# A change to a kernel

A Trainium2 kernel in raw Bass. Each change is traced through the code before it is run; then its result is given, and at the end why.

## The inputs

From the reference program:

~~~python
kernel_name = 'mk_adaln_attn_ffn_d1_seqx_r8_e46ab3'
~~~

The reference program's inputs, by name, type and shape:

~~~text
x: float32 [32, 32, 512]
itok_B_0_15: int32 [32]
L0_cond_weights: float32 [16, 32, 32]
L0_attn_wq: float32 [512, 4096]
L0_attn_wk: float32 [512, 1024]
L0_attn_wv: float32 [512, 1024]
L0_attn_wo: float32 [4096, 512]
L0_cond2_weights: float32 [16, 32, 32]
L0_ffn_qweight: float32 [512, 512]
L0_ffn_weight_scale: float32 []
L0_ffn_bias: float32 [512]
~~~

## The kernel

This version passes the check below. Parts that the changes do not touch are left out, as marked.

~~~python
from contextlib import ExitStack
import numpy as np
import concourse.bass as bass
from concourse import mybir
F32 = mybir.dt.float32
F32R = mybir.dt.float32r
BF16 = mybir.dt.bfloat16
I32 = mybir.dt.int32
ALU = mybir.AluOpType
ACT = mybir.ActivationFunctionType
AX_X = mybir.AxisListType.X
P = 128
BATCH, T, HID = 32, 32, 512
HEADS, KV, HD = 32, 8, 128
CONDS = 16
REP = HEADS // KV
ROWS = BATCH * T
TILES = ROWS // P
BPT = P // T
KC = HID // P
HALF = ROWS // 2
TPU = TILES // 2
BPU = HALF // T
ITEMS = 1 + REP
SCALE = 1.0 / float(np.sqrt(HD))
MASKED = -1.0e30
FP8_MAX = 448.0
EXP_BITS = 0x7F800000
HALF_BIT = 0x00400000
SHIFT = float(2 ** 20)
LEAST = 1.5 * 2.0 ** 14
C_COS, C_SIN, C_SVAL, C_CSEL, C_BLOCK, C_IDENT, C_TRI, C_ONE = 0, 32, 64, 68, 100, 104, 232, 360
C_WIDTH = C_ONE + P
V_LATE = 2
ITEM_BANK = [0, 1, 2, 0, 1]
def constant_table():
    theta, factor, hi_ff, lo_ff, orig_max = 500000.0, 8.0, 4.0, 1.0, 1024
    inv = 1.0 / theta ** (np.arange(0, HD, 2, dtype=np.float64) / HD)
    wavelen = 2.0 * np.pi / inv
    low_wl, high_wl = orig_max / lo_ff, orig_max / hi_ff
# ... lines 41 to 58 left out
def build(nc, x, itok, cond_w, wq, wk, wv, wo, cond2_w, qweight, w_scale, bias, consts, out):
    with ExitStack() as ctx:
        def sb(name, shape, dt=F32):
            return ctx.enter_context(nc.sbuf_tensor(name, shape, dt))
        def sem(name):
            return ctx.enter_context(nc.semaphore(name))
# ... lines 65 to 68 left out
        xacc = sb("xacc", [P, TILES, HID])
        hT_hi = sb("hT_hi", [P, KC, ROWS], F32R)
        hT_lo = sb("hT_lo", [P, KC, ROWS], F32R)
        v_all = sb("v_all", [P, TILES, KV * HD])
# ... lines 73 to 85 left out
        q_cos = [sb(f"q_cos{i}", [P, HALF]) for i in range(2)]
        q_swap = [sb(f"q_swap{i}", [P, HALF]) for i in range(2)]
        s_nat = sb("s_nat", [P, TPU * REP, T])
        s_exp = sb("s_exp", [P, TPU * REP, T])
        p_tr = sb("p_tr", [P, TPU * REP, T])
# ... lines 91 to 101 left out
        wT = sb("wT", [P, KC, HID], BF16)
        wsc = sb("wsc", [P, 1])
        y_max = sb("y_max", [P, TILES])
        f_max = sb("f_max", [P, TILES])
        col = sb("col", [P, 12])
        row = sb("row", [1, 4])
        ones_r = sb("ones_r", [1, P], F32R)
        bank = [ctx.enter_context(nc.psum_tensor(f"bank{i}", [P, 512], F32)) for i in range(8)]
# ... lines 110 to 123 left out
        qk_hi_done, qk_lo_done, wo_hi_done, wo_lo_done = (sem(n) for n in ("qk_hi_done", "qk_lo_done", "wo_hi_done", "wo_lo_done"))
        proj_mm, swap_done, rope_mul, rope_done = sem("proj_mm"), sem("swap_done"), sem("rope_mul"), sem("rope_done")
        scores_mm, soft_step, exp_done = sem("scores_mm"), sem("soft_step"), sem("exp_done")
        p_hi_done, p_lo_done, v_hi_done, v_lo_done = (sem(n) for n in ("p_hi_done", "p_lo_done", "v_hi_done", "v_lo_done"))
        pv_mm, o_hi_done, o_lo_done, wo_mm, acc_done = (sem(n) for n in ("pv_mm", "o_hi_done", "o_lo_done", "wo_mm", "acc_done"))
        y_mm, y_copied, y_amax, tail_mm, tail_vec = (sem(n) for n in ("y_mm", "y_copied", "y_amax", "tail_mm", "tail_vec"))
        y_scaled, y8_step, bias_step, bias_done, bias_hi_done = (sem(n) for n in ("y_scaled", "y8_step", "bias_step", "bias_done", "bias_hi_done"))
        f_mm, f_amax, f_kept, f_step, f_div_done, f_clip, f_clip_pool, result = (
            sem(n) for n in ("f_mm", "f_amax", "f_kept", "f_step", "f_div_done", "f_clip", "f_clip_pool", "result"))
        x_rows = x.rearrange("(j b) c h -> j (b c) h", b=BPT)
        out_rows = out.rearrange("(j b) c h -> j (b c) h", b=BPT)
        wq_v = wq.rearrange("(c p) n -> p c n", p=P)
        wk_v = wk.rearrange("(c p) n -> p c n", p=P)
        wv_v = wv.rearrange("(c p) n -> p c n", p=P)
        wo_v = wo.rearrange("(h p) n -> p h n", p=P)
# ... lines 139 to 146 left out
        flat = lambda a: a[:].rearrange("p a t -> p (a t)")
# ... lines 148 to 154 left out
        w8 = lambda c: q_cos[c // 2][:].bitcast(BF16)[:, (c % 2) * HID:(c % 2 + 1) * HID]
        y8 = q_rot[:].bitcast(BF16).rearrange("p h (a n) -> p (h a) n", a=2)
        bias_row = raw_k[0:1].rearrange("p c n -> p (c n)")
        bias_sc = k_rot[0:1, :]
        bias_hi = wk_hi[0:1].rearrange("p c n -> p (c n)")
        bias_lo = wk_lo[0:1].rearrange("p c n -> p (c n)")
        f_div = [q_cos[0][:], q_cos[1][:], q_swap[0][:], q_swap[1][:]]
        f_keep = v_all[:, 0, 0:HID]
        by_t = lambda a: a.rearrange("p (b t) -> p b t", t=T)
        y_t = lambda t: (raw_q if t < TPU else raw_o)[:, t % TPU, :]
        tmp_scaled = [s_nat[:].rearrange("p a t -> p (a t)"), s_exp[:].rearrange("p a t -> p (a t)")]
        tmp_sum = p_tr[:].rearrange("p a t -> p (a t)")
        def select_pair(eng, i):
            eq_b = tok_eq[:, :, 2 * i * BPT:2 * (i + 1) * BPT].unsqueeze(3).broadcast_to([P, 4, 2 * BPT, T])
            return eng.tensor_tensor(selector[i], eq_b, csel_b, ALU.mult)
        block = ctx.enter_context(nc.Block())
        @block.sync
        def _(sp):
            sp.dma_start(tok_i[:], itok.unsqueeze(0).broadcast_to([P, BATCH])).then_inc(dma_cond, 16)
            sp.dma_start(wcond[:, :, 0:T], cond_v).then_inc(dma_cond, 16)
            sp.dma_start(wcond[:, :, T:2 * T], cond2_v).then_inc(dma_cond, 16)
            sp.dma_start(cst[:], consts).then_inc(dma_const, 16)
            sp.dma_start(wsc[:], w_scale.broadcast_to([P, 1])).then_inc(dma_cond, 16)
            for t in range(0, TILES, 2):
                sp.dma_start(xacc[:, t:t + 2, :], x_rows[t:t + 2].rearrange("t p h -> p t h")).then_inc(dma_x[t // 2], 16)
                if t == 2:
                    sp.dma_start(raw_o[:], wv_v[:, :, 0:512]).then_inc(dma_wv, 16)
            sp.wait_ge(dma_wv, 16)
            sp.dma_start(raw_q[:], wv_v[:, :, 512:1024]).then_inc(dma_wv, 16)
            sp.dma_start(raw_k[:], wk_v[:, :, 0:HD]).then_inc(dma_qk, 16)
            sp.dma_start(q_rot[:], qw_v).then_inc(dma_ffn, 16)
            def load_weights(g):
                if isinstance(g, int) and g == 0:
                    sp.wait_ge(wv_lo_done, 2 * KC)
                else:
                    sp.wait_ge(qk_lo_done, g * ITEMS)
                    sp.dma_start(raw_k[:], wk_v[:, :, bass.ds(g * HD, HD)]).then_inc(dma_qk, 16)
                sp.dma_start(raw_q[:], wq_v[:, :, bass.ds(g * REP * HD, REP * HD)]).then_inc(dma_qk, 16)
                if not (isinstance(g, int) and g == 0):
                    sp.wait_ge(wo_lo_done, g * REP)
                sp.dma_start(raw_o[:], wo_v[:, bass.ds(g * REP, REP), :]).then_inc(dma_o, 16)
            load_weights(0)
            with sp.Fori(1, KV) as g:
                load_weights(g)
            sp.wait_ge(qk_lo_done, KV * ITEMS)
            sp.dma_start(bias_row, bias.unsqueeze(0)).then_inc(dma_ffn, 16)
            for t in range(TILES):
                sp.wait_ge(result, t + 1)
                sp.dma_start(out_rows[t], xacc[:, t, :]).then_inc(dma_out, 16)
            sp.wait_ge(dma_out, 16 * TILES)
        @block.gpsimd
        def _(pool):
            pool.memset(ones_r[:].bitcast(F32), 1.0)
            pool.memset(pb_hi[:].bitcast(F32), 0.0)
            pool.memset(pb_lo[:].bitcast(F32), 0.0).then_inc(const_done, 1)
            def qk_lo(g):
                for k in range(ITEMS):
                    pool.wait_ge(qk_hi_done, g * ITEMS + k + 1)
                    raw, hi, lo = ((raw_k[:], wk_hi[:], wk_lo[:]) if k == 0 else
                                   (w[:, :, (k - 1) * HD:k * HD] for w in (raw_q, wq_hi, wq_lo)))
                    pool.tensor_tensor(lo, raw, hi.bitcast(F32), ALU.subtract).then_inc(qk_lo_done, 1)
            def wo_lo_split(g, heads):
                for h in heads:
                    pool.wait_ge(wo_hi_done, g * REP + h + 1)
                    pool.tensor_tensor(wo_lo[:, h, :], raw_o[:, h, :], wo_hi[:, h, :].bitcast(F32),
                                       ALU.subtract).then_inc(wo_lo_done, 1)
            def v_low(g, r):
                u = 2 * g + r
                pool.wait_ge(v_hi_done, u + 1)
                pool.tensor_tensor(v_lo[:], v_all[:, r * TPU:(r + 1) * TPU, bass.ds(g * HD, HD)],
                                   v_hi[:].bitcast(F32), ALU.subtract).then_inc(v_lo_done, 1)
            def rope_add(g, r, k):
                n = 2 * ITEMS * g + ITEMS * r + k
                b = (ITEMS * r + k) % 2
                pool.wait_ge(rope_mul, n + 1)
                if not (isinstance(g, int) and 2 * g + r == 0):
                    pool.wait_ge(scores_mm, 2 * g + r)
                else:
                    pool.wait_ge(wT_done, 1)
                dst = k_rot[:] if k == 0 else q_rot[:, k - 1, :]
                pool.tensor_tensor(dst, q_cos[b][:], q_swap[b][:], ALU.add).then_inc(rope_done, 1)
            pool.wait_ge(tok_step, 2)
            for i in (0, 2):
                select_pair(pool, i).then_inc(sel_lhs_pool, 1)
            for c in range(2 * KC):
                raw, hi, lo = ((raw_o, wo_hi, wo_lo) if c < KC else (raw_q, o_hi, o_lo))
                pool.wait_ge(wv_hi_done, c + 1)
                pool.tensor_tensor(lo[:, c % KC, :], raw[:, c % KC, :], hi[:, c % KC, :].bitcast(F32),
                                   ALU.subtract).then_inc(wv_lo_done, 1)
            qk_lo(0)
            wo_lo_split(0, range(REP))
            def stage(cur, split_wo=None, split_qk=None):
                if split_wo is not None:
                    wo_lo_split(split_wo, range(0, 2))
                rope_add(*cur, 0)
                if split_wo is not None:
                    wo_lo_split(split_wo, range(2, 4))
                for k in range(1, ITEMS):
                    rope_add(*cur, k)
                if split_qk is not None:
                    qk_lo(split_qk)
                v_low(*cur)
            stage((0, 0))
            stage((0, 1), split_qk=1)
            with pool.Fori(1, KV - 1) as g:
                stage((g, 0))
                stage((g, 1), split_wo=g, split_qk=g + 1)
            stage((KV - 1, 0))
            stage((KV - 1, 1), split_wo=KV - 1)
            for t in range(0, TILES, 2):
                pool.wait_ge(f_div_done, t + 1)
                pool.tensor_scalar(f_div[t % 4], f_div[t % 4], FP8_MAX, -FP8_MAX, ALU.min, ALU.max).then_inc(f_clip_pool, 1)
        @block.scalar
        def _(act):
            act.wait_ge(dma_const, 16)
            act.activation(ident_bf[:], ident, ACT.Copy).then_inc(const_done, 1)
            act.activation(tri_bf[:], cst[:, C_TRI:C_TRI + P], ACT.Copy).then_inc(const_done, 1)
            act.activation(pos_bf[:], cst[:, C_IDENT:C_IDENT + T].unsqueeze(1).broadcast_to([P, TPU * REP, T]),
                           ACT.Copy).then_inc(const_done, 1)
            def h_high(t):
                act.wait_ge(h_mm, t + 1)
                act.activation(hT_hi[:, :, t * P:(t + 1) * P], q_ps[t % 3][:].rearrange("p (c r) -> p c r", c=KC),
                               ACT.Copy).then_inc(h_hi_done, 1)
            def wv_high(c):
                raw, hi = (raw_o, wo_hi) if c < KC else (raw_q, o_hi)
                act.wait_ge(dma_wv, 16 if c < KC else 32)
                act.activation(hi[:, c % KC, :], raw[:, c % KC, :], ACT.Copy).then_inc(wv_hi_done, 1)
            for c in range(KC):
                wv_high(c)
# ... lines 284 to 287 left out
            for c in range(KC):
                act.wait_ge(dma_ffn, 16)
                if c >= 2:
                    act.wait_ge(w8_step, 3 * (c - 1))
                act.activation(tmp_scaled[c % 2], q_rot[:, c, :], ACT.Copy, scale=SHIFT).then_inc(w8_scaled, 1)
            def qk_high(g, items):
                act.wait_ge(dma_qk, 32 * (g + 1))
                for k in items:
                    if not (isinstance(g, int) and g == 0):
                        act.wait_ge(proj_mm, 2 * ITEMS * g - ITEMS + k + 1)
                    raw, hi = ((raw_k[:], wk_hi[:]) if k == 0 else
                               (w[:, :, (k - 1) * HD:k * HD] for w in (raw_q, wq_hi)))
                    act.activation(hi, raw, ACT.Copy).then_inc(qk_hi_done, 1)
            def wo_high(g, heads):
                act.wait_ge(dma_o, 16 * (g + 1))
                if isinstance(g, int) and g == 0:
                    act.wait_ge(v_mm, TILES)
                else:
                    act.wait_ge(wo_mm, 2 * TPU * g)
                for h in heads:
                    act.activation(wo_hi[:, h, :], raw_o[:, h, :], ACT.Copy).then_inc(wo_hi_done, 1)
# ... lines 309 to 317 left out
            def v_high(g, r):
                u = 2 * g + r
                if not (isinstance(g, int) and u == 0):
                    act.wait_ge(pv_mm, TPU * u)
                else:
                    act.wait_ge(v_copied, 2 * TILES)
                act.activation(v_hi[:], v_all[:, r * TPU:(r + 1) * TPU, bass.ds(g * HD, HD)],
                               ACT.Copy).then_inc(v_hi_done, 1)
            def exponent(g, r):
                u = 2 * g + r
                act.wait_ge(soft_step, 7 * u + 3)
                act.activation(s_exp[:], s_nat[:], ACT.Exp, scale=SCALE).then_inc(exp_done, 1)
            def p_high(g, r):
                u = 2 * g + r
                act.wait_ge(soft_step, 7 * u + 7)
                if isinstance(g, int) and u == 0:
                    act.wait_ge(const_done, 4)
                else:
                    act.wait_ge(pv_mm, TPU * u)
                for b in range(BPT):
                    s = slice(T * b, T * b + T)
                    act.activation(pb_hi[s, :, b, :], p_tr[s, :, :], ACT.Copy).then_inc(p_hi_done, 1)
            def o_high(g, r, j):
                u = 2 * g + r
                act.wait_ge(pv_mm, TPU * u + j + 1)
                if not (isinstance(g, int) and u == 0):
                    act.wait_ge(wo_mm, TPU * u - TPU + j + 1)
                elif j == 0:
                    act.wait_ge(v_mm, 2 * TILES)
                act.activation(o_hi[:, j, :], o_ps[j % 2][:], ACT.Copy).then_inc(o_hi_done, 1)
            qk_high(0, range(ITEMS))
            wo_high(0, range(REP))
            def stage(cur, last, split_wo=None, split_qk=None):
                if split_wo is not None:
                    wo_high(split_wo, range(0, 2))
                swap(*cur, 0)
                if split_wo is not None:
                    wo_high(split_wo, range(2, 4))
                swap(*cur, 1)
                swap(*cur, 2)
                swap(*cur, 3)
                if last is not None:
                    o_high(*last, 0)
                    o_high(*last, 1)
                swap(*cur, 4)
                if split_qk is not None:
                    qk_high(split_qk, range(0, 2))
                if last is not None:
                    o_high(*last, 2)
                if split_qk is not None:
                    qk_high(split_qk, range(2, 4))
                if last is not None:
                    o_high(*last, 3)
                if split_qk is not None:
                    qk_high(split_qk, range(4, 5))
                v_high(*cur)
                exponent(*cur)
                p_high(*cur)
            stage((0, 0), None)
            stage((0, 1), (0, 0), split_qk=1)
            with act.Fori(1, KV - 1) as g:
                stage((g, 0), (g - 1, 1))
                stage((g, 1), (g, 0), split_wo=g, split_qk=g + 1)
            stage((KV - 1, 0), (KV - 2, 1))
            stage((KV - 1, 1), (KV - 1, 0), split_wo=KV - 1)
            def y_copy(t):
                act.wait_ge(y_mm, t + 1)
                if t == 0:
                    act.wait_ge(qk_lo_done, KV * ITEMS)
                    act.wait_ge(wo_lo_done, KV * REP)
                act.activation(y_t(t), q_ps[t % 3][:], ACT.Copy).then_inc(y_copied, 1)
            last = (KV - 1, 1)
            for t in range(TPU):
                y_copy(t)
            o_high(*last, 0)
            o_high(*last, 1)
            o_high(*last, 2)
            y_copy(TPU)
            o_high(*last, 3)
            for t in range(TPU + 1, TILES):
                y_copy(t)
            for t in range(TILES):
                if t == 0:
                    act.wait_ge(tail_vec, 4)
                elif t >= 2:
                    act.wait_ge(y8_step, 3 * (t - 1))
                act.activation(q_swap[t % 2][:], y_t(t), ACT.Copy, scale=col[:, 1:2]).then_inc(y_scaled, 1)
                if t == 0:
                    act.wait_ge(tail_vec, 5)
                act.activation(tmp_scaled[t % 2], y_t(t), ACT.Copy, scale=col[:, 2:3]).then_inc(y_scaled, 1)
                if t == 0:
                    act.wait_ge(bias_done, 1)
                    act.activation(bias_hi, bias_sc, ACT.Copy).then_inc(bias_hi_done, 1)
                if t == 4:
                    act.wait_ge(f_amax, 1)
                    act.activation(f_keep, bank[0][:], ACT.Copy).then_inc(f_kept, 1)
            act.wait_ge(tail_vec, 10)
            for t in range(TILES):
                if t >= 4:
                    act.wait_ge(result, t - 3)
                act.activation(f_div[t % 4], f_keep if t == 0 else bank[t][:], ACT.Copy,
                               scale=col[:, 9:10]).then_inc(f_div_done, 1)
        @block.tensor
        def _(pe):
            pe.wait_ge(wc_step, 5)
            for t in range(TILES):
                pe.wait_ge(sel_lhs if t // 2 % 2 else sel_lhs_pool, t // 4 + 1)
                for k in range(4):
                    for i in range(3):
# ... lines 427 to 429 left out
                if t % TPU == TPU - 1:
                    mm.then_inc(sel_mm, 1)
            for t in range(TILES):
                pe.wait_ge(wbd_done, 1 if t < TPU else 3)
                pe.wait_ge(dma_x[t // 2], 16)
                if t >= 3:
                    pe.wait_ge(h_lo_done, t - 2)
                for c in range(KC):
                    mm = pe.matmul(q_ps[t % 3][:, c * P:(c + 1) * P], xacc[:, t, c * P:(c + 1) * P],
                                   wbd1[t // TPU][:, t % TPU, :, :], start=True, stop=True)
                mm.then_inc(h_mm, 1)
            def three_pass(dst, pairs, first_wait=None):
                n = len(pairs)
                for i, ((l_hi, l_lo), (r_hi, r_lo)) in enumerate(pairs):
                    pe.matmul(dst, l_hi, r_hi, start=(i == 0), stop=False)
                    pe.matmul(dst, l_hi, r_lo, start=False, stop=False)
                    mm = pe.matmul(dst, l_lo, r_hi, start=False, stop=(i == n - 1))
                return mm
            def values(i):
                n, t = divmod(i, TILES)
                hi, lo = (wo_hi, wo_lo) if n == 0 else (o_hi, o_lo)
                if t == 0:
                    pe.wait_ge(wv_lo_done, KC * (n + 1))
                pe.wait_ge(h_lo_done, t + 1)
                if i >= 2:
                    pe.wait_ge(v_copied, i - 1)
                rows = slice(t * P, (t + 1) * P)
                three_pass(w_ps[i % 2][:], [((hT_hi[:, c, rows], hT_lo[:, c, rows]), (hi[:, c, :], lo[:, c, :]))
                                            for c in range(KC)]).then_inc(v_mm, 1)
# ... lines 459 to 470 left out
            def project(g, r, items):
                u = 2 * g + r
                zero = isinstance(g, int) and u == 0
                rows = slice(r * HALF, (r + 1) * HALF)
                for k in items:
                    n = 2 * ITEMS * g + ITEMS * r + k
                    if r == 0:
                        pe.wait_ge(qk_lo_done, g * ITEMS + k + 1)
                    if not zero:
                        pe.wait_ge(rope_mul, n - 2 if k in (0, 1) else (n - 4 if k == 2 else n - 2))
                    elif k >= 3:
                        pe.wait_ge(rope_mul, n - 2)
                    w = (wk_hi, wk_lo) if k == 0 else (wq_hi, wq_lo)
                    cols = slice(0, HD) if k == 0 else slice((k - 1) * HD, k * HD)
                    three_pass(q_ps[ITEM_BANK[k]][:],
                               [((w[0][:, c, cols], w[1][:, c, cols]), (hT_hi[:, c, rows], hT_lo[:, c, rows]))
                                for c in range(KC)]).then_inc(proj_mm, 1)
            def scores(g, r):
# ... lines 489 to 495 left out
                for j in range(TPU):
                    for b in range(BPT):
                        cols = slice((j * BPT + b) * T, (j * BPT + b + 1) * T)
                        mm = pe.matmul(s_ps[T * b:T * (b + 1), j * P:(j + 1) * P], k_rot[:, cols], q_rot[:, :, cols],
                                       start=False, stop=True, skip_group_check=True)
                mm.then_inc(scores_mm, 1)
            def attend(g, r, j):
                u = 2 * g + r
                if j == 0:
                    pe.wait_ge(p_lo_done, BPT * (u + 1))
                    pe.wait_ge(v_lo_done, u + 1)
                if not (isinstance(g, int) and u == 0 and j < 2):
                    pe.wait_ge(o_lo_done, TPU * u + j - 1)
                elif j == 0:
                    pe.wait_ge(wT_done, 1)
                heads = slice(j * REP, (j + 1) * REP)
                three_pass(o_ps[j % 2][:], [((v_hi[:, j, :], v_lo[:, j, :]),
                                             (pb_hi[:, heads, :, :], pb_lo[:, heads, :, :]))]).then_inc(pv_mm, 1)
            def project_out(g, r, j):
                u = 2 * g + r
                if j == 0:
                    pe.wait_ge(wo_lo_done, REP * (g + 1))
                pe.wait_ge(o_lo_done, TPU * u + j + 1)
                if not (isinstance(g, int) and u == 0 and j < 2):
                    pe.wait_ge(acc_done, TPU * u + j - 1)
                elif j == 0:
                    pe.wait_ge(v_copied, 2 * TILES)
                three_pass(w_ps[j % 2][:],
                           [((o_hi[:, j, h * P:(h + 1) * P], o_lo[:, j, h * P:(h + 1) * P]),
                             (wo_hi[:, h, :], wo_lo[:, h, :])) for h in range(REP)]).then_inc(wo_mm, 1)
            def stage(cur, last, late_values=()):
                project(*cur, range(ITEMS - 1 if last else ITEMS))
                for i in late_values:
                    values(i)
                if last is not None:
                    attend(*last, 0)
                    attend(*last, 1)
                    project(*cur, range(ITEMS - 1, ITEMS))
                    for j in range(2):
                        project_out(*last, j)
                        attend(*last, j + 2)
                scores(*cur)
                if last is not None:
                    project_out(*last, 2)
                    project_out(*last, 3)
            stage((0, 0), None, range(2 * TILES - V_LATE, 2 * TILES))
            stage((0, 1), (0, 0))
            with pe.Fori(1, KV) as g:
                stage((g, 0), (g - 1, 1))
                stage((g, 1), (g, 0))
            def mix2(t):
                pe.wait_ge(acc_done, TPU * 2 * (KV - 1) + t + 1)
                if t == 0:
                    pe.wait_ge(rope_mul, 2 * ITEMS * KV)
                if t >= 3:
                    pe.wait_ge(y_copied, t - 2)
                for c in range(KC):
                    mm = pe.matmul(q_ps[t % 3][:, c * P:(c + 1) * P], xacc[:, t, c * P:(c + 1) * P],
                                   wbd2[:, t, :, :], start=True, stop=True)
                mm.then_inc(y_mm, 1)
            last = (KV - 1, 1)
            for t in range(TPU):
                mix2(t)
            attend(*last, 0)
            attend(*last, 1)
            project_out(*last, 0)
            attend(*last, 2)
            project_out(*last, 1)
            mix2(TPU)
            attend(*last, 3)
            project_out(*last, 2)
            mix2(TPU + 1)
# ... lines 568 to 570 left out
            def spread_max(n):
                ps = s_ps if n == 0 else q_ps[0]
                pe.wait_ge(tail_vec, 5 * n + 1)
                if n == 1:
                    pe.wait_ge(f_kept, 1)
                pe.transpose(ps[0:1, 0:P], col[:, 4 * n:4 * n + 1], ident).then_inc(tail_mm, 1)
                pe.wait_ge(tail_vec, 5 * n + 2)
                pe.matmul(ps[:, P:P + 1], cst[0:1, C_ONE:C_ONE + P], row[0:1, n:n + 1],
                          start=True, stop=True).then_inc(tail_mm, 1)
            spread_max(0)
            for t in range(TILES):
                pe.wait_ge(y8_step, 3 * (t + 1))
                for c in range(KC):
                    pe.matmul(bank[t][:], y8[:, t, c * P:(c + 1) * P], wT[:, c, :], start=(c == 0), stop=False)
                if t == 0:
                    pe.wait_ge(bias_done, 2)
                pe.matmul(bank[t][:], ones_r[:], bias_hi, start=False, stop=False)
                pe.matmul(bank[t][:], ones_r[:], bias_lo, start=False, stop=True).then_inc(f_mm, 1)
            spread_max(1)
        @block.vector
        def _(dve):
            dve.wait_ge(dma_cond, 64)
            dve.wait_ge(dma_const, 16)
            dve.tensor_copy(tok_f[:], tok_i[:]).then_inc(tok_step, 1)
# ... lines 595 to 599 left out
            dve.wait_ge(wc_step, 1)
            dve.tensor_tensor(wc_rest, wcond, wc_part[0], ALU.subtract).then_inc(wc_step, 1)
            dve.wait_ge(wc_step, 2)
            dve.tensor_copy(wc_part[1], wc_rest).then_inc(wc_step, 1)
            dve.wait_ge(wc_step, 3)
            dve.tensor_tensor(wc_rest, wc_rest, wc_part[1], ALU.subtract).then_inc(wc_step, 1)
            dve.wait_ge(wc_step, 4)
            dve.tensor_copy(wc_part[2], wc_rest).then_inc(wc_step, 1)
# ... lines 608 to 610 left out
            for half in range(2):
                dve.wait_ge(sel_mm, half + 1)
                picked = sel_ps[half][:, 0:TPU * 64].rearrange("p (t w d) -> p t w d", w=2, d=T)
                for w, dst in enumerate((wbd1[half], wbd2[:, half * TPU:(half + 1) * TPU])):
                    dve.tensor_tensor(dst, picked[:, :, w, :].unsqueeze(2).broadcast_to([P, TPU, BPT, T]), block_b,
                                      ALU.mult).then_inc(wbd_done, 1)
            def h_low(t):
                dve.wait_ge(h_hi_done, t + 1)
                cols = slice(t * P, (t + 1) * P)
                dve.tensor_tensor(hT_lo[:, :, cols], q_ps[t % 3][:].rearrange("p (c r) -> p c r", c=KC),
                                  hT_hi[:, :, cols].bitcast(F32), ALU.subtract).then_inc(h_lo_done, 1)
            for t in range(TILES):
                h_low(t)
            def round_e4m3(dst, scaled, plain, total, done, n):
                dve.tensor_scalar(scaled.bitcast(I32), scaled.bitcast(I32), EXP_BITS, HALF_BIT,
                                  ALU.bitwise_and, ALU.bitwise_or).then_inc(done, 1)
                dve.wait_ge(done, 3 * n + 1)
                dve.scalar_tensor_tensor(out=total, in0=scaled, scalar=LEAST, in1=plain, op0=ALU.max,
                                         op1=ALU.add).then_inc(done, 1)
                dve.wait_ge(done, 3 * n + 2)
                dve.scalar_tensor_tensor(out=dst, in0=scaled, scalar=LEAST, in1=total, op0=ALU.max,
                                         op1=ALU.subtract).then_inc(done, 1)
            def v_copy(i):
                n, t = divmod(i, TILES)
                dve.wait_ge(v_mm, i + 1)
                dve.tensor_copy(v_all[:, t, n * 512:(n + 1) * 512], w_ps[i % 2][:]).then_inc(v_copied, 1)
# ... lines 637 to 648 left out
            def rope(g, r, k):
                n = 2 * ITEMS * g + ITEMS * r + k
                b = (ITEMS * r + k) % 2
                dve.wait_ge(swap_done, n + 1)
                if not (isinstance(g, int) and 2 * g + r == 0 and k < 2):
                    dve.wait_ge(rope_done, n - 1)
                dve.tensor_tensor(by_t(q_swap[b][:]), by_t(q_swap[b][:]), sin_b, ALU.mult)
                dve.tensor_tensor(by_t(q_cos[b][:]), by_t(q_ps[ITEM_BANK[k]][:]), cos_b,
                                  ALU.mult).then_inc(rope_mul, 1)
# ... lines 658 to 683 left out
            def p_low(g, r):
                u = 2 * g + r
                for b in range(BPT):
                    s = slice(T * b, T * b + T)
                    dve.wait_ge(p_hi_done, BPT * u + b + 1)
                    if b == 0 and not (isinstance(g, int) and u == 0):
                        dve.wait_ge(pv_mm, TPU * u)
                    dve.tensor_tensor(pb_lo[s, :, b, :], p_tr[s, :, :], pb_hi[s, :, b, :].bitcast(F32),
                                      ALU.subtract).then_inc(p_lo_done, 1)
            def o_low(g, r, j):
                u = 2 * g + r
                dve.wait_ge(o_hi_done, TPU * u + j + 1)
                dve.tensor_tensor(o_lo[:, j, :], o_ps[j % 2][:], o_hi[:, j, :].bitcast(F32),
                                  ALU.subtract).then_inc(o_lo_done, 1)
            def accumulate(g, r, j):
                u = 2 * g + r
                tile = r * TPU + j
                dve.wait_ge(wo_mm, TPU * u + j + 1)
                if not (isinstance(g, int) and g == 0):
                    dve.wait_ge(acc_done, TPU * u - TPU)
                dve.tensor_tensor(xacc[:, tile, :], xacc[:, tile, :], w_ps[j % 2][:], ALU.add).then_inc(acc_done, 1)
            def stage(cur, last, late_values=()):
                for k in range(4):
                    rope(*cur, k)
                if last is not None:
                    o_low(*last, 0)
                    o_low(*last, 1)
                rope(*cur, 4)
                for i in late_values:
                    v_copy(i)
                if last is not None:
                    accumulate(*last, 0)
                    o_low(*last, 2)
                    accumulate(*last, 1)
                    o_low(*last, 3)
                for step in range(3):
                    soft(*cur, step)
                if last is not None:
                    accumulate(*last, 2)
                for step in range(3, 7):
                    soft(*cur, step)
                if last is not None:
                    accumulate(*last, 3)
                p_low(*cur)
            stage((0, 0), None, range(2 * TILES - V_LATE, 2 * TILES))
            stage((0, 1), (0, 0))
            with dve.Fori(1, KV) as g:
                stage((g, 0), (g - 1, 1))
                stage((g, 1), (g, 0))
            def y_largest(t):
                dve.wait_ge(y_copied, t + 1)
                dve.tensor_reduce(y_max[:, t:t + 1], y_t(t), AX_X, ALU.max,
                                  apply_absolute_value=True).then_inc(y_amax, 1)
            last = (KV - 1, 1)
            for t in range(TPU):
                y_largest(t)
            o_low(*last, 0)
            o_low(*last, 1)
            accumulate(*last, 0)
            o_low(*last, 2)
            accumulate(*last, 1)
            o_low(*last, 3)
            y_largest(TPU)
            accumulate(*last, 2)
            y_largest(TPU + 1)
# ... lines 749 to 751 left out
            def spread_largest(n, per_tile, ready):
                ps = s_ps if n == 0 else q_ps[0]
                dve.wait_ge(ready, TILES)
                dve.tensor_reduce(col[:, 4 * n:4 * n + 1], per_tile[:], AX_X, ALU.max).then_inc(tail_vec, 1)
                dve.wait_ge(tail_mm, 2 * n + 1)
                dve.tensor_reduce(row[0:1, n:n + 1], ps[0:1, 0:P], AX_X, ALU.max).then_inc(tail_vec, 1)
                dve.wait_ge(tail_mm, 2 * n + 2)
                return ps[:, P:P + 1]
            amax = spread_largest(0, y_max, y_amax)
            dve.tensor_scalar(col[:, 3:4], amax, 1e-12, 1.0 / FP8_MAX, ALU.max, ALU.mult).then_inc(tail_vec, 1)
            dve.wait_ge(tail_vec, 3)
            dve.reciprocal(col[:, 1:2], col[:, 3:4]).then_inc(tail_vec, 1)
            dve.wait_ge(tail_vec, 4)
            dve.tensor_scalar(col[:, 2:3], col[:, 1:2], SHIFT, None, ALU.mult).then_inc(tail_vec, 1)
            dve.tensor_scalar(col[:, 8:9], col[:, 3:4], wsc[:, 0:1], None, ALU.mult).then_inc(bias_step, 1)
            dve.wait_ge(bias_step, 1)
            dve.reciprocal(col[0:1, 10:11], col[0:1, 8:9]).then_inc(bias_step, 1)
            dve.wait_ge(bias_step, 2)
            dve.wait_ge(dma_ffn, 32)
            dve.tensor_scalar(bias_sc, bias_row, col[0:1, 10:11], None, ALU.mult).then_inc(bias_done, 1)
            def f_largest(t):
                dve.wait_ge(f_mm, t + 1)
                dve.tensor_reduce(f_max[:, t:t + 1], bank[t][:], AX_X, ALU.max,
                                  apply_absolute_value=True).then_inc(f_amax, 1)
            for t in range(TILES):
                dve.wait_ge(y_scaled, 2 * (t + 1))
                round_e4m3(y8[:, t, :], tmp_scaled[t % 2], q_swap[t % 2][:], tmp_sum, y8_step, t)
                if t == 0:
                    dve.wait_ge(bias_hi_done, 1)
                    dve.tensor_tensor(bias_lo, bias_sc, bias_hi.bitcast(F32), ALU.subtract).then_inc(bias_done, 1)
                if t >= 2:
                    f_largest(t - 2)
            f_largest(TILES - 2)
            f_largest(TILES - 1)
            amax = spread_largest(1, f_max, f_amax)
            dve.tensor_scalar(col[:, 5:6], amax, col[:, 8:9], 1e-12, ALU.mult, ALU.max).then_inc(tail_vec, 1)
            dve.wait_ge(tail_vec, 8)
            dve.tensor_scalar(col[:, 7:8], col[:, 5:6], 1.0 / FP8_MAX, None, ALU.mult).then_inc(tail_vec, 1)
            dve.wait_ge(tail_vec, 9)
            dve.reciprocal(col[:, 6:7], col[:, 7:8]).then_inc(f_step, 1)
            dve.wait_ge(f_step, 1)
            dve.tensor_scalar(col[:, 9:10], col[:, 6:7], col[:, 8:9], None, ALU.mult).then_inc(tail_vec, 1)
            for t in range(TILES):
                if t % 2:
                    dve.wait_ge(f_div_done, t + 1)
                    dve.tensor_scalar(f_div[t % 4], f_div[t % 4], FP8_MAX, -FP8_MAX, ALU.min, ALU.max).then_inc(f_clip, 1)
                    dve.wait_ge(f_clip, t // 2 + 1)
                else:
                    dve.wait_ge(f_clip_pool, t // 2 + 1)
                dve.scalar_tensor_tensor(out=xacc[:, t, :], in0=f_div[t % 4], scalar=col[:, 7:8], in1=xacc[:, t, :],
                                         op0=ALU.mult, op1=ALU.add).then_inc(result, 1)
_INS = ["x", "itok_B_0_15", "L0_cond_weights", "L0_attn_wq", "L0_attn_wk", "L0_attn_wv", "L0_attn_wo",
        "L0_cond2_weights", "L0_ffn_qweight", "L0_ffn_weight_scale", "L0_ffn_bias"]
def kernel(**inputs):
    import concourse.bacc as bacc
    from concourse.bass_utils import run_bass_kernel_spmd
    nc = bacc.Bacc("TRN2", target_bir_lowering=False, num_devices=1)
    arrays, args = {}, []
    for name in _INS:
        a = np.ascontiguousarray(inputs[name])
        if a.ndim == 0:
            a = a.reshape(1)
        arrays[f"in_{name}"] = a
    arrays["in_constants"] = constant_table()
    for name, a in arrays.items():
        args.append(nc.dram_tensor(name, a.shape, mybir.dt.from_np(a.dtype), kind="ExternalInput").ap())
    out = nc.dram_tensor("out_0", (BATCH, T, HID), F32, kind="ExternalOutput").ap()
    build(nc, *args, out)
    r = run_bass_kernel_spmd(nc, [arrays], core_ids=[0])
    return r.results[0]["out_0"]
~~~

## The check

Each version is built for the chip and then run in the instruction-level simulator with its race detector on. The run must end, and the outputs must be finite and agree with the reference within bounds. A version can fail by a data race, a semaphore race, a deadlock, NaN or inf, wrong values, a read of memory that it has not written, or a refusal by the build. The simulator fills memory that was never written with NaN and refuses most reads of bytes that still belong to an earlier tile.

## Change 1, to the kernel above

~~~diff
--- before.py
+++ after.py
@@ -31,7 +31,8 @@
 LEAST = 1.5 * 2.0 ** 14
 C_COS, C_SIN, C_SVAL, C_CSEL, C_BLOCK, C_IDENT, C_TRI, C_ONE = 0, 32, 64, 68, 100, 104, 232, 360
 C_WIDTH = C_ONE + P
-V_LATE = 2
+V_LATE = 4
+BY_POOL = (1, 3)
 ITEM_BANK = [0, 1, 2, 0, 1]
 def constant_table():
     theta, factor, hi_ff, lo_ff, orig_max = 500000.0, 8.0, 4.0, 1.0, 1024
@@ -127,9 +128,11 @@
         p_hi_done, p_lo_done, v_hi_done, v_lo_done = (sem(n) for n in ("p_hi_done", "p_lo_done", "v_hi_done", "v_lo_done"))
         pv_mm, o_hi_done, o_lo_done, wo_mm, acc_done = (sem(n) for n in ("pv_mm", "o_hi_done", "o_lo_done", "wo_mm", "acc_done"))
         y_mm, y_copied, y_amax, tail_mm, tail_vec = (sem(n) for n in ("y_mm", "y_copied", "y_amax", "tail_mm", "tail_vec"))
-        y_scaled, y8_step, bias_step, bias_done, bias_hi_done = (sem(n) for n in ("y_scaled", "y8_step", "bias_step", "bias_done", "bias_hi_done"))
-        f_mm, f_amax, f_kept, f_step, f_div_done, f_clip, f_clip_pool, result = (
-            sem(n) for n in ("f_mm", "f_amax", "f_kept", "f_step", "f_div_done", "f_clip", "f_clip_pool", "result"))
+        y_div_done, y_exp_done, y8_magic, y8_sum, y8_done = (
+            sem(n) for n in ("y_div_done", "y_exp_done", "y8_magic", "y8_sum", "y8_done"))
+        bias_step, bias_done, bias_hi_done = (sem(n) for n in ("bias_step", "bias_done", "bias_hi_done"))
+        f_mm, f_amax, f_kept, f_step, f_div_done, f_clip, f_back, result, result_pool = (
+            sem(n) for n in ("f_mm", "f_amax", "f_kept", "f_step", "f_div_done", "f_clip", "f_back", "result", "result_pool"))
         x_rows = x.rearrange("(j b) c h -> j (b c) h", b=BPT)
         out_rows = out.rearrange("(j b) c h -> j (b c) h", b=BPT)
         wq_v = wq.rearrange("(c p) n -> p c n", p=P)
@@ -158,10 +161,13 @@
         bias_sc = k_rot[0:1, :]
         bias_hi = wk_hi[0:1].rearrange("p c n -> p (c n)")
         bias_lo = wk_lo[0:1].rearrange("p c n -> p (c n)")
-        f_div = [q_cos[0][:], q_cos[1][:], q_swap[0][:], q_swap[1][:]]
+        y_div = lambda t: v_all[:, t, 0:HID]
+        y_exp = lambda t: v_all[:, t, HID:2 * HID]
+        f_div = lambda t: v_all[:, t, HID:2 * HID]
         f_keep = v_all[:, 0, 0:HID]
         by_t = lambda a: a.rearrange("p (b t) -> p b t", t=T)
         y_t = lambda t: (raw_q if t < TPU else raw_o)[:, t % TPU, :]
+        y_sum = [flat(p_tr), flat(s_nat)]
         tmp_scaled = [s_nat[:].rearrange("p a t -> p (a t)"), s_exp[:].rearrange("p a t -> p (a t)")]
         tmp_sum = p_tr[:].rearrange("p a t -> p (a t)")
         def select_pair(eng, i):
@@ -199,7 +205,10 @@
             sp.wait_ge(qk_lo_done, KV * ITEMS)
             sp.dma_start(bias_row, bias.unsqueeze(0)).then_inc(dma_ffn, 16)
             for t in range(TILES):
-                sp.wait_ge(result, t + 1)
+                if t in BY_POOL:
+                    sp.wait_ge(result_pool, BY_POOL.index(t) + 1)
+                else:
+                    sp.wait_ge(result, t + 1 - sum(p < t for p in BY_POOL))
                 sp.dma_start(out_rows[t], xacc[:, t, :]).then_inc(dma_out, 16)
             sp.wait_ge(dma_out, 16 * TILES)
         @block.gpsimd
@@ -261,9 +270,9 @@
                 stage((g, 1), split_wo=g, split_qk=g + 1)
             stage((KV - 1, 0))
             stage((KV - 1, 1), split_wo=KV - 1)
-            for t in range(0, TILES, 2):
-                pool.wait_ge(f_div_done, t + 1)
-                pool.tensor_scalar(f_div[t % 4], f_div[t % 4], FP8_MAX, -FP8_MAX, ALU.min, ALU.max).then_inc(f_clip_pool, 1)
+            for i, t in enumerate(BY_POOL):
+                pool.wait_ge(f_back, i + 1)
+                pool.tensor_tensor(xacc[:, t, :], f_div(t), xacc[:, t, :], ALU.add).then_inc(result_pool, 1)
         @block.scalar
         def _(act):
             act.wait_ge(dma_const, 16)
@@ -370,9 +379,12 @@
                     o_high(*last, 3)
                 if split_qk is not None:
                     qk_high(split_qk, range(4, 5))
-                v_high(*cur)
+                if last is not None:
+                    v_high(*cur)
                 exponent(*cur)
                 p_high(*cur)
+                if last is None:
+                    v_high(*cur)
             stage((0, 0), None)
             stage((0, 1), (0, 0), split_qk=1)
             with act.Fori(1, KV - 1) as g:
@@ -387,10 +399,11 @@
                     act.wait_ge(wo_lo_done, KV * REP)
                 act.activation(y_t(t), q_ps[t % 3][:], ACT.Copy).then_inc(y_copied, 1)
             last = (KV - 1, 1)
-            for t in range(TPU):
+            for t in range(TPU - 1):
                 y_copy(t)
             o_high(*last, 0)
             o_high(*last, 1)
+            y_copy(TPU - 1)
             o_high(*last, 2)
             y_copy(TPU)
             o_high(*last, 3)
@@ -399,24 +412,25 @@
             for t in range(TILES):
                 if t == 0:
                     act.wait_ge(tail_vec, 4)
-                elif t >= 2:
-                    act.wait_ge(y8_step, 3 * (t - 1))
-                act.activation(q_swap[t % 2][:], y_t(t), ACT.Copy, scale=col[:, 1:2]).then_inc(y_scaled, 1)
-                if t == 0:
+                act.activation(y_div(t), y_t(t), ACT.Copy, scale=col[:, 1:2]).then_inc(y_div_done, 1)
+                if t == 1:
                     act.wait_ge(tail_vec, 5)
-                act.activation(tmp_scaled[t % 2], y_t(t), ACT.Copy, scale=col[:, 2:3]).then_inc(y_scaled, 1)
-                if t == 0:
+                if t > 0:
+                    act.activation(y_exp(t), y_t(t), ACT.Copy, scale=col[:, 2:3]).then_inc(y_exp_done, 1)
+                if t == 1:
                     act.wait_ge(bias_done, 1)
                     act.activation(bias_hi, bias_sc, ACT.Copy).then_inc(bias_hi_done, 1)
-                if t == 4:
-                    act.wait_ge(f_amax, 1)
-                    act.activation(f_keep, bank[0][:], ACT.Copy).then_inc(f_kept, 1)
+            act.wait_ge(f_amax, 1)
+            act.activation(f_keep, bank[0][:], ACT.Copy).then_inc(f_kept, 1)
             act.wait_ge(tail_vec, 10)
-            for t in range(TILES):
-                if t >= 4:
-                    act.wait_ge(result, t - 3)
-                act.activation(f_div[t % 4], f_keep if t == 0 else bank[t][:], ACT.Copy,
+            def f_divide(t):
+                act.activation(f_div(t), f_keep if t == 0 else bank[t][:], ACT.Copy,
                                scale=col[:, 9:10]).then_inc(f_div_done, 1)
+            for t in range(TILES):
+                f_divide(t)
+                if t - 1 in BY_POOL:
+                    act.wait_ge(f_clip, t)
+                    act.activation(f_div(t - 1), f_div(t - 1), ACT.Copy, scale=col[:, 7:8]).then_inc(f_back, 1)
         @block.tensor
         def _(pe):
             pe.wait_ge(wc_step, 5)
@@ -523,9 +537,9 @@
                 three_pass(w_ps[j % 2][:],
                            [((o_hi[:, j, h * P:(h + 1) * P], o_lo[:, j, h * P:(h + 1) * P]),
                              (wo_hi[:, h, :], wo_lo[:, h, :])) for h in range(REP)]).then_inc(wo_mm, 1)
-            def stage(cur, last, late_values=()):
+            def stage(cur, last, late_values=((), ())):
                 project(*cur, range(ITEMS - 1 if last else ITEMS))
-                for i in late_values:
+                for i in late_values[0]:
                     values(i)
                 if last is not None:
                     attend(*last, 0)
@@ -538,7 +552,10 @@
                 if last is not None:
                     project_out(*last, 2)
                     project_out(*last, 3)
-            stage((0, 0), None, range(2 * TILES - V_LATE, 2 * TILES))
+                for i in late_values[1]:
+                    values(i)
+            late = range(2 * TILES - V_LATE, 2 * TILES)
+            stage((0, 0), None, (late[:V_LATE // 2], late[V_LATE // 2:]))
             stage((0, 1), (0, 0))
             with pe.Fori(1, KV) as g:
                 stage((g, 0), (g - 1, 1))
@@ -554,10 +571,11 @@
                                    wbd2[:, t, :, :], start=True, stop=True)
                 mm.then_inc(y_mm, 1)
             last = (KV - 1, 1)
-            for t in range(TPU):
+            for t in range(TPU - 1):
                 mix2(t)
             attend(*last, 0)
             attend(*last, 1)
+            mix2(TPU - 1)
             project_out(*last, 0)
             attend(*last, 2)
             project_out(*last, 1)
@@ -579,13 +597,21 @@
                           start=True, stop=True).then_inc(tail_mm, 1)
             spread_max(0)
             for t in range(TILES):
-                pe.wait_ge(y8_step, 3 * (t + 1))
-                for c in range(KC):
-                    pe.matmul(bank[t][:], y8[:, t, c * P:(c + 1) * P], wT[:, c, :], start=(c == 0), stop=False)
                 if t == 0:
+                    pe.wait_ge(y8_done, 1)
+                    for c in range(KC):
+                        pe.matmul(bank[t][:], y8[:, t, c * P:(c + 1) * P], wT[:, c, :], start=(c == 0), stop=False)
                     pe.wait_ge(bias_done, 2)
-                pe.matmul(bank[t][:], ones_r[:], bias_hi, start=False, stop=False)
-                pe.matmul(bank[t][:], ones_r[:], bias_lo, start=False, stop=True).then_inc(f_mm, 1)
+                    pe.matmul(bank[t][:], ones_r[:], bias_hi, start=False, stop=False)
+                    pe.matmul(bank[t][:], ones_r[:], bias_lo, start=False, stop=True).then_inc(f_mm, 1)
+                else:
+                    pe.matmul(bank[t][:], ones_r[:], bias_hi, start=True, stop=False)
+                    pe.matmul(bank[t][:], ones_r[:], bias_lo, start=False, stop=False)
+                    pe.wait_ge(y8_done, t + 1)
+                    for c in range(KC):
+                        mm = pe.matmul(bank[t][:], y8[:, t, c * P:(c + 1) * P], wT[:, c, :], start=False,
+                                       stop=(c == KC - 1))
+                    mm.then_inc(f_mm, 1)
             spread_max(1)
         @block.vector
         def _(dve):
@@ -702,14 +728,14 @@
                 if not (isinstance(g, int) and g == 0):
                     dve.wait_ge(acc_done, TPU * u - TPU)
                 dve.tensor_tensor(xacc[:, tile, :], xacc[:, tile, :], w_ps[j % 2][:], ALU.add).then_inc(acc_done, 1)
-            def stage(cur, last, late_values=()):
+            def stage(cur, last, late_values=((), ())):
                 for k in range(4):
                     rope(*cur, k)
                 if last is not None:
                     o_low(*last, 0)
                     o_low(*last, 1)
                 rope(*cur, 4)
-                for i in late_values:
+                for i in late_values[0]:
                     v_copy(i)
                 if last is not None:
                     accumulate(*last, 0)
@@ -724,8 +750,11 @@
                     soft(*cur, step)
                 if last is not None:
                     accumulate(*last, 3)
+                for i in late_values[1]:
+                    v_copy(i)
                 p_low(*cur)
-            stage((0, 0), None, range(2 * TILES - V_LATE, 2 * TILES))
+            late = range(2 * TILES - V_LATE, 2 * TILES)
+            stage((0, 0), None, (late[:V_LATE // 2], late[V_LATE // 2:]))
             stage((0, 1), (0, 0))
             with dve.Fori(1, KV) as g:
                 stage((g, 0), (g - 1, 1))
@@ -735,10 +764,12 @@
                 dve.tensor_reduce(y_max[:, t:t + 1], y_t(t), AX_X, ALU.max,
                                   apply_absolute_value=True).then_inc(y_amax, 1)
             last = (KV - 1, 1)
-            for t in range(TPU):
-                y_largest(t)
+            y_largest(0)
+            y_largest(1)
             o_low(*last, 0)
             o_low(*last, 1)
+            y_largest(2)
+            y_largest(3)
             accumulate(*last, 0)
             o_low(*last, 2)
             accumulate(*last, 1)
@@ -763,20 +794,39 @@
             dve.reciprocal(col[:, 1:2], col[:, 3:4]).then_inc(tail_vec, 1)
             dve.wait_ge(tail_vec, 4)
             dve.tensor_scalar(col[:, 2:3], col[:, 1:2], SHIFT, None, ALU.mult).then_inc(tail_vec, 1)
-            dve.tensor_scalar(col[:, 8:9], col[:, 3:4], wsc[:, 0:1], None, ALU.mult).then_inc(bias_step, 1)
-            dve.wait_ge(bias_step, 1)
-            dve.reciprocal(col[0:1, 10:11], col[0:1, 8:9]).then_inc(bias_step, 1)
-            dve.wait_ge(bias_step, 2)
-            dve.wait_ge(dma_ffn, 32)
-            dve.tensor_scalar(bias_sc, bias_row, col[0:1, 10:11], None, ALU.mult).then_inc(bias_done, 1)
+            def magic(t):
+                if t > 0:
+                    dve.wait_ge(y_exp_done, t)
+                else:
+                    dve.wait_ge(bias_step, 1)
+                dve.tensor_scalar(y_exp(t).bitcast(I32), y_exp(t).bitcast(I32), EXP_BITS, HALF_BIT,
+                                  ALU.bitwise_and, ALU.bitwise_or).then_inc(y8_magic, 1)
             def f_largest(t):
                 dve.wait_ge(f_mm, t + 1)
                 dve.tensor_reduce(f_max[:, t:t + 1], bank[t][:], AX_X, ALU.max,
                                   apply_absolute_value=True).then_inc(f_amax, 1)
-            for t in range(TILES):
-                dve.wait_ge(y_scaled, 2 * (t + 1))
-                round_e4m3(y8[:, t, :], tmp_scaled[t % 2], q_swap[t % 2][:], tmp_sum, y8_step, t)
+            dve.wait_ge(tail_vec, 5)
+            dve.tensor_scalar(y_exp(0), y_t(0), col[:, 2:3], None, ALU.mult).then_inc(bias_step, 1)
+            dve.tensor_scalar(col[:, 8:9], col[:, 3:4], wsc[:, 0:1], None, ALU.mult).then_inc(bias_step, 1)
+            magic(0)
+            dve.wait_ge(bias_step, 2)
+            dve.reciprocal(col[0:1, 10:11], col[0:1, 8:9]).then_inc(bias_step, 1)
+            for t in range(TILES):
+                dve.wait_ge(y_div_done, t + 1)
+                dve.wait_ge(y8_magic, t + 1)
+                dve.scalar_tensor_tensor(out=y_sum[t % 2], in0=y_exp(t), scalar=LEAST, in1=y_div(t), op0=ALU.max,
+                                         op1=ALU.add).then_inc(y8_sum, 1)
                 if t == 0:
+                    dve.wait_ge(bias_step, 3)
+                    dve.wait_ge(dma_ffn, 32)
+                    dve.tensor_scalar(bias_sc, bias_row, col[0:1, 10:11], None, ALU.mult).then_inc(bias_done, 1)
+                elif t < TILES - 1:
+                    magic(t + 1)
+                dve.wait_ge(y8_sum, t + 1)
+                dve.scalar_tensor_tensor(out=y8[:, t, :], in0=y_exp(t), scalar=LEAST, in1=y_sum[t % 2], op0=ALU.max,
+                                         op1=ALU.subtract).then_inc(y8_done, 1)
+                if t == 0:
+                    magic(1)
                     dve.wait_ge(bias_hi_done, 1)
                     dve.tensor_tensor(bias_lo, bias_sc, bias_hi.bitcast(F32), ALU.subtract).then_inc(bias_done, 1)
                 if t >= 2:
@@ -791,15 +841,21 @@
             dve.reciprocal(col[:, 6:7], col[:, 7:8]).then_inc(f_step, 1)
             dve.wait_ge(f_step, 1)
             dve.tensor_scalar(col[:, 9:10], col[:, 6:7], col[:, 8:9], None, ALU.mult).then_inc(tail_vec, 1)
-            for t in range(TILES):
-                if t % 2:
-                    dve.wait_ge(f_div_done, t + 1)
-                    dve.tensor_scalar(f_div[t % 4], f_div[t % 4], FP8_MAX, -FP8_MAX, ALU.min, ALU.max).then_inc(f_clip, 1)
-                    dve.wait_ge(f_clip, t // 2 + 1)
-                else:
-                    dve.wait_ge(f_clip_pool, t // 2 + 1)
-                dve.scalar_tensor_tensor(out=xacc[:, t, :], in0=f_div[t % 4], scalar=col[:, 7:8], in1=xacc[:, t, :],
+            def clip(t):
+                dve.wait_ge(f_div_done, t + 1)
+                dve.tensor_scalar(f_div(t), f_div(t), FP8_MAX, -FP8_MAX, ALU.min, ALU.max).then_inc(f_clip, 1)
+            clip(0)
+            for t in range(TILES):
+                if t in BY_POOL:
+                    continue
+                if t + 1 in BY_POOL:
+                    clip(t + 1)
+                dve.wait_ge(f_clip, t + 1)
+                dve.scalar_tensor_tensor(out=xacc[:, t, :], in0=f_div(t), scalar=col[:, 7:8], in1=xacc[:, t, :],
                                          op0=ALU.mult, op1=ALU.add).then_inc(result, 1)
+                following = t + 2 if t + 1 in BY_POOL else t + 1
+                if following < TILES:
+                    clip(following)
 _INS = ["x", "itok_B_0_15", "L0_cond_weights", "L0_attn_wq", "L0_attn_wk", "L0_attn_wv", "L0_attn_wo",
         "L0_cond2_weights", "L0_ffn_qweight", "L0_ffn_weight_scale", "L0_ffn_bias"]
 def kernel(**inputs):
~~~

### Trace

**Step 1. Hunks, in order.**
- Constants: `V_LATE` 2→4, new `BY_POOL = (1, 3)`.
- Semaphores: `y_scaled`, `y8_step`, `f_clip_pool` go; `y_div_done`, `y_exp_done`, `y8_magic`, `y8_sum`, `y8_done`, `f_back`, `result_pool` come.
- Views: `y_div(t)` is `v_all[:, t, 0:512]`; `y_exp(t)` and `f_div(t)` are `v_all[:, t, 512:1024]`; `y_sum` is `p_tr`/`s_nat`.
- sync: output waits are split by owner.
- gpsimd: final adds for tiles 1 and 3.
- scalar: `v_high(0,0)` moves behind `p_high`; `y_copy(3)` moves; the y scaling loop, `f_keep`, and the division with `f_back` change.
- tensor: `values(14)`, `values(15)` follow `scores(0,0)`; `mix2(3)` moves; bias matmuls come first for t≥1.
- vector: late `v_copy`, `y_largest` order, pipelined rounding, `clip`.

**Step 2. Late values.** TILES = 8, so `late` is 12..15, split (12,13) and (14,15). PE runs `project(0,0)`, values 12 and 13, `scores`, values 14 and 15. `values(14)` waits `v_copied` ≥ 13, which is `v_copy(12)`; 15 waits 14. DVE copies 12 and 13 after `rope(…,4)`, and 14 and 15 after soft step 6. Could this cycle? `scores` needs ropes, which come before those copies. ACT does `exponent`, `p_high`, then `v_high(0,0)` with `act.wait_ge(v_copied, 2 * TILES)`. Had `v_high` stayed first, the exponent would block the soft steps that precede `v_copy(14)`; the move removes that. `p_low(0,0)` needs `p_hi_done` only, and ACT issues that before `v_high`. No cycle.

**Step 3. Weights and banks of the late values.** Values 12..15 read `o_hi`/`o_lo`. The first overwrite, `o_high(0,0,0)`, has `act.wait_ge(v_mm, 2 * TILES)`; `o_low` follows `o_hi_done`. The first reuse of `w_ps` is `project_out(0,0,0)`, which waits `v_copied` ≥ 16. Pool's `v_low(0,0)` waits `v_hi_done`, so it sees the copies transitively, and later `v_high` calls sit behind the same ACT wait. The early loops are in omitted lines (459 to 470, 637 to 648), as are `constant_table`, `scores`, `soft` and `swap`; whether they follow `V_LATE` cannot be read here.

**Step 4. The mix2 move.** PE: mix2 0,1,2, attend 0,1, mix2(3), project_out 0, attend 2, project_out 1, mix2(4). `mix2(3)` waits `acc_done` ≥ 60, produced by stage (7,1), and `y_copied` ≥ 1. ACT: y_copy 0,1,2, o_high 0,1, y_copy(3), o_high 2. DVE: y_largest 0,1, o_low 0,1, y_largest 2,3, accumulate 0. `y_largest(3)` needs `y_copied` 4, hence mix2(3), hence attend(1), whose wait `o_lo_done` ≥ 60 is already met. `accumulate(0)` needs `wo_mm` 61, and `project_out(0)` needs `o_lo_done` 61 from the DVE entry before. Mix2(4) needs `acc_done` 61. Every item depends on something earlier in its queue order.

**Step 5. Is `v_all` free when scratch overwrites it?** ACT writes `y_div(0)` after `tail_vec` 4. That needs `y_amax` 8, `y_copied` 8, mix2(7) and `acc_done` 64. The last accumulate needs `pv_mm`, and attend waited `v_lo_done` 16, the completion of pool's last read. DVE's write of `y_exp(0)` comes later still. Free.

**Step 6. Rounding chain.** DVE waits `tail_vec` 5, writes `y_exp(0)` (`bias_step` 1) and `col[:, 8:9]` (2). `magic(0)` waits `bias_step` ≥ 1: can the second increment meet it? Both come from one DVE queue, which the Trainium skill's TensorE page calls strict FIFO, so the first arrives first. The reciprocal waits 2.
- t=0: `y_div_done` 1, `y8_magic` 1, sum into `p_tr`; `bias_sc` after `bias_step` 3; `y8_sum` 1; y8 write; `magic(1)` waits `y_exp_done` 1, made by ACT at t=1.
- ACT at t=1 writes `y_exp(1)` before waiting `bias_done` 1, which DVE raised before `magic(1)`. Then `bias_hi_done` releases `bias_lo`. No cycle.
- t=2: the sum overwrites `p_tr`, last read by y8(0). DVE has since waited `y8_sum` 2, whose producer was issued after y8(0), and `y8_magic` 3. Ordered.
- t=6: `magic(7)` waits `y_exp_done` 7, ACT's last. At t=7 there is no magic; `y8_magic` ends at 8.
Each read-after-write crosses a wait: sum after magic, y8 after sum. That matters because the VectorE page says the DRAIN does not protect such reads.

**Step 7. Bias first.** For t≥1 the bias matmul has `start=True` over all of `bank[t]` on 128 partitions, then bias low, then four y8 matmuls with `start=False`. By the PSUM page, the first clears and sets the bits and the rest add. Might it overwrite a bank still being read? PE has passed `bias_done` 2, behind DVE's read of `amax` and behind `y_copied` 8 and `acc_done` 64; o_low is older too. `bias_lo` is complete. Only the fp32 summation order changes, and the later stage clips rather than rounds.

**Step 8. `f_keep`.** It aliases `y_div(0)`. `act.wait_ge(f_amax, 1)` places it after DVE's sum(0) and after DVE's read of `bank[0]`. `spread_max(1)` waits `f_kept` before touching `q_ps[0]`. `f_divide(0)` reads `f_keep` after `tail_vec` 10, which lies behind `f_kept`. The `f_div(t)` bytes were last read by rounding, also behind 10. DVE's `amax` read is behind it as well.

**Step 9. Clip and division.** Clips run 0,1 | 2,3 | 4,5,6,7, so `f_clip` = t+1 means clip(t) is done. ACT: divide 0,1,2, wait `f_clip` 2, rescale tile 1 (`f_back` 1), divide 3,4, wait `f_clip` 4, rescale tile 3. DVE clip(2) needs `f_div_done` 3, issued before ACT's wait; clip(3) needs 4, issued after clip(1) releases ACT; clip(5) needs 6, after clip(3). No cycle. The in-place rescale is behind clip and ahead of pool through `f_back`. `col[:, 7:8]` is `tail_vec` 9, covered by 10.

**Step 10. Pool and output.** Pool's `tensor_tensor` has SBUF operands only, on tiles DVE skips with `continue`. Sync waits `result` 1, 2, 3, 4, 5, 6 for tiles 0,2,4,5,6,7, and `result_pool` 1, 2 for tiles 1,3. Six DVE results exist. The values equal clip·scale + x, as before.

**Step 11. Shapes and names.** `flat(p_tr)` is 16·32 = 512 wide, matching `y_exp`. The int32 bitcast keeps width. No printed user of the removed semaphores remains, and no SBUF is added.

**Step 12. Weighing.** Nothing found survives. The riskiest new access is the scratch in `v_all`, closed by `pe.wait_ge(v_lo_done, u + 1)` through the `acc_done`/`y_copied`/`y_amax` chain. The riskiest ordering is the late `v_copy`, closed by placing `v_high(0,0)` after `p_high`. Omitted lines leave a small remainder. The forecast is that the version passes.

Verdict before the run: it passes the check (chance of passing: 91 in 100).

### Result

The version passed the check.

## Why change 1 passed

A near version failed with a data race:

~~~text
RaceCondition: Single-core race (core 0)
WRITE(p_tr) without proper synchronization with prior op READ(p_tr) which is DVE instruction #540, but this WRITE is only synchronized with DVE instructions through #539.
Prior Instruction I-2644 : DVE TensorScalarPtr wait:S[y8_sum]>=2 out=[dt.bfloat16@q_rot_set+512:[[4096, 128], [1, 512]]] in=[dt.float32@v_all_set+1536:[[8192, 128], [1, 512]], 24576, dt.float32@p_tr_set:[[512, 128], [1, 512]]] op0=AluOpType.max reverse0=False op1=AluOpType.subtract reverse1=False apply_transpose=False is_tensor_scalar_addr=False is_scalar_tensor_tensor=True is_tensor_tensor_scan=False negate_second_output=False  update:S[y8_done]++1
[cut]
~~~

From that version to this one:

~~~diff
--- before.py
+++ after.py
@@ -168,4 +168,5 @@
         by_t = lambda a: a.rearrange("p (b t) -> p b t", t=T)
         y_t = lambda t: (raw_q if t < TPU else raw_o)[:, t % TPU, :]
+        y_sum = [flat(p_tr), flat(s_nat)]
         tmp_scaled = [s_nat[:].rearrange("p a t -> p (a t)"), s_exp[:].rearrange("p a t -> p (a t)")]
         tmp_sum = p_tr[:].rearrange("p a t -> p (a t)")
@@ -814,5 +815,5 @@
                 dve.wait_ge(y_div_done, t + 1)
                 dve.wait_ge(y8_magic, t + 1)
-                dve.scalar_tensor_tensor(out=tmp_sum, in0=y_exp(t), scalar=LEAST, in1=y_div(t), op0=ALU.max,
+                dve.scalar_tensor_tensor(out=y_sum[t % 2], in0=y_exp(t), scalar=LEAST, in1=y_div(t), op0=ALU.max,
                                          op1=ALU.add).then_inc(y8_sum, 1)
                 if t == 0:
@@ -823,5 +824,5 @@
                     magic(t + 1)
                 dve.wait_ge(y8_sum, t + 1)
-                dve.scalar_tensor_tensor(out=y8[:, t, :], in0=y_exp(t), scalar=LEAST, in1=tmp_sum, op0=ALU.max,
+                dve.scalar_tensor_tensor(out=y8[:, t, :], in0=y_exp(t), scalar=LEAST, in1=y_sum[t % 2], op0=ALU.max,
                                          op1=ALU.subtract).then_inc(y8_done, 1)
                 if t == 0:
~~~

The easiest place to break was the pipelined rounding. For a middle tile DVE issues sum(t), `magic(t + 1)`, then y8(t), which reads the sum. Sum(t+1) waits on `y8_magic` t+2, and that increment comes from the magic issued before y8(t), so it does not cover y8(t)'s read.

The near version had one buffer, `tmp_sum`, on `p_tr`. Its message names the prior read: the instruction with `wait:S[y8_sum]>=2`, in `v_all_set+1536` and `p_tr_set`, out `q_rot_set+512`, which is y8(1), DVE #540. The write is likely sum(2), ordered only through #539, likely magic(2). Sum(1) escaped because `magic(1)` follows y8(0).

`y_sum = [flat(p_tr), flat(s_nat)]` with `y_sum[t % 2]` sets the reuses of one buffer two tiles apart. Sum(2) overwrites what y8(0) read and sum(3) what y8(1) read; the waits `y8_magic` ≥ 3 and ≥ 4 are met by magics issued after those reads.

The rule, from the message: a DVE write must be synchronized past the prior DVE read of the same bytes. The TensorE page calls DVE strict FIFO, and the VectorE page measured stale data only for read-after-write, so whether the near version would harm a chip is not run.

The trace in hindsight. The forecast was right. Step 6 decided it: at t=2 the sum overwrites `p_tr`, last read by y8(0), with `y8_sum` 2 and `y8_magic` 3 waited since. That is the true reason, though the step tested only the `p_tr` half, did not name the `s_nat` reuse at t=3, and step 12 ranked the `v_all` scratch as riskier. Steps 2 and 3 leaned on left-out lines (`soft`, `scores`, the early value and copy loops); the pass settles for the simulator that these follow `V_LATE`.

To carry over. When a same-engine DVE pipeline issues the next item's preparation before the current item's last read, check that the wait ahead of the next write to a scratch buffer is met by that read itself or by a compute instruction issued after it; if not, a second buffer, another wait, an explicit drain or moving the preparation behind the read can satisfy the simulator's race detector.
